# A change to a kernel

A Trainium2 kernel in raw Bass. Each change is traced through the code before it is run; then its result is given, and at the end why.

## The inputs

The reference program's inputs, by name, type and shape:

~~~text
r_ids: int32 [2048, 26]
L0_rec_emb: float32 [125000, 64]
L0_rec_cross_w: float32 [3, 1664]
L0_rec_cross_b: float32 [3, 1664]
L0_rec_w1: float32 [1664, 1024]
L0_rec_b1: float32 [1024]
L0_rec_w2: float32 [1024, 512]
L0_rec_b2: float32 [512]
L0_rec_w3: float32 [512, 256]
L0_rec_b3: float32 [256]
L0_rec_out_w: float32 [1920, 1]
L0_rec_out_b: float32 []
~~~

## The kernel

This version passes the check below.

~~~python
import concourse.bass as bass
from concourse import mybir
from contextlib import ExitStack
def dcn_ranker_kernel(nc, r_ids, emb, cross_w, cross_b, w1, b1, w2, b2, w3, b3, out_w, out_b, out):
    F32 = mybir.dt.float32
    F32R = mybir.dt.float32r
    I32 = mybir.dt.int32
    ALU = mybir.AluOpType
    ACT = mybir.ActivationFunctionType
    P = 128
    B, F = r_ids.shape
    H, E = emb.shape
    D = F * E
    N1, N2, N3 = w1.shape[1], w2.shape[1], w3.shape[1]
    CROSS = cross_w.shape[0]
    TILES = B // P
    K1, K2, K3 = D // P, N1 // P, N2 // P
    VECS = CROSS + 1
    W1C = N1 + VECS
    FPK = P // E
    SIZES = [4, 4, 3, 2]
    NG = len(SIZES)
    GROUPS = [list(range(sum(SIZES[:g]), sum(SIZES[:g + 1]))) for g in range(NG)]
    assert sum(SIZES) == K1
    LAST_SIZES = [4, 4, 2, 1, 1, 1]
    LAST_GROUPS = [list(range(sum(LAST_SIZES[:g]), sum(LAST_SIZES[:g + 1]))) for g in range(len(LAST_SIZES))]
    assert sum(LAST_SIZES) == K1
    def groups(t):
        return LAST_GROUPS if t == TILES - 1 else GROUPS
    FIRST = GROUPS[0][-1] * FPK + FPK
    FINAL = LAST_GROUPS[3][0] * FPK
    assert FIRST % 8 == 0
    def checked(t, f):
        if t == 0 and f < FIRST:
            return False
        return f % 8 == 1 or t == TILES - 1 and f >= FINAL
    def fields(ks):
        return range(ks[0] * FPK, (ks[-1] + 1) * FPK)
    cut = -(-W1C // 3)
    cut += cut % 2
    PIECES = [(0, cut), (cut, W1C - (W1C - cut) // 2), (W1C - (W1C - cut) // 2, W1C)]
    assert all((b - a) % 2 == 0 and 256 <= b - a <= 512 for a, b in PIECES)
    HB = N1 // P // 2
    assert N1 % P == 0 and N2 == 4 * P and N3 <= 512 and NG % 2 == 0 and HB * P <= 512
    STAGE = N1
    W2K, W3K = STAGE // N2, STAGE // N3
    LOADS = [("w1", k, 1) for k in range(K1)]
    LOADS += [("w2", k, W2K) for k in range(0, K2, W2K)]
    LOADS += [("w3", k, W3K) for k in range(0, K3, W3K)]
    SLOTS = 4
    W2_SPLIT = K1 + K2 // W2K
    FREED = [8, 9]
    SLOT = [n % SLOTS if n <= FREED[1] else 2 + n % 2 for n in range(len(LOADS))]
    BEFORE = [max((m for m in range(n) if SLOT[m] == SLOT[n]), default=None) for n in range(len(LOADS))]
    USE = [sum(SLOT[m] == SLOT[n] for m in range(n + 1)) for n in range(len(LOADS))]
    SPLITS = [range(0, 6), range(6, 10), range(10, 13), range(13, len(LOADS))]
    assert GROUPS[1][-1] * P + P == STAGE and FREED == [max(n for n in range(len(LOADS)) if SLOT[n] == i) for i in range(2)]
    assert all(GROUPS[g][-1] < SPLITS[g].stop for g in range(NG))
    ctx = ExitStack()
    with ctx:
        def sb(name, shape, dt=F32):
            return ctx.enter_context(nc.sbuf_tensor(name, shape, dt))
        def pb(name):
            return ctx.enter_context(nc.psum_tensor(name, [P, 512], F32))
        def sem(name):
            return ctx.enter_context(nc.semaphore(name))
        w1_hi, w1_lo = sb("w1_hi", [P, K1, W1C], F32R), sb("w1_lo", [P, K1, W1C], F32R)
        w2_hi, w2_lo = sb("w2_hi", [P, K2, N2], F32R), sb("w2_lo", [P, K2, N2], F32R)
        w3_hi, w3_lo = sb("w3_hi", [P, K3, N3], F32R), sb("w3_lo", [P, K3, N3], F32R)
        stage = sb("stage", [P, SLOTS, STAGE])
        h1, h2, h3 = stage[:, 2, :], stage[:, 3, 0:N2], stage[:, 3, N2:N2 + N3]
        b1_rows, b2_rows, b3_rows = sb("b1_rows", [P, N1]), sb("b2_rows", [P, N2]), sb("b3_rows", [P, N3])
        out_w_rows = sb("out_w_rows", [P, N3])
        out_b_rows = sb("out_b_rows", [P, 1])
        x_raw = sb("x_raw", [P, D])
        assert 2 * STAGE >= D
        x_buf = [x_raw[:, :], stage[:, 0:2, :].rearrange("p s c -> p (s c)")]
        xT_hi, xT_lo = sb("xT_hi", [P, K1, P], F32R), sb("xT_lo", [P, K1, P], F32R)
        h1T_hi, h1T_lo = sb("h1T_hi", [P, K2, P], F32R), sb("h1T_lo", [P, K2, P], F32R)
        h2T_hi, h2T_lo = sb("h2T_hi", [P, K3, P], F32R), sb("h2T_lo", [P, K3, P], F32R)
        end_row = sb("end_row", [P, E])
        ids = sb("ids", [P, TILES * F], I32)
        idx = sb("idx", [P, TILES * F], I32)
        assert 2 * TILES * F <= N1
        clamped, wrap = b1_rows[:, 0:TILES * F], b1_rows[:, TILES * F:2 * TILES * F]
        VR = (2 * CROSS + 1) * K1
        vec_rows = sb("vec_rows", [VR, P])
        vec_cols = sb("vec_cols", [P, VR])
        identity = sb("identity", [P, P])
        ones = sb("ones", [P, P])
        bias_sums = sb("bias_sums", [P, CROSS, K1])
        products = sb("products", [P, K1])
        sums, partials = sb("sums", [P, CROSS]), sb("partials", [P, CROSS])
        consts = sb("consts", [P, CROSS])
        dots = sb("dots", [P, TILES, VECS])
        h3_dots = sb("h3_dots", [P, TILES])
        scale = sb("scale", [P, TILES])
        term = sb("term", [P, TILES])
        logits = sb("logits", [P, TILES])
        result = sb("result", [P, TILES])
        table = sb("table", [P, 1])
        l1_bank = [pb(f"l1_bank{i}") for i in range(3)]
        l2_bank = pb("l2_bank")
        x_bank = [pb(f"x_bank{i}") for i in range(2)]
        h_bank = [pb(f"h_bank{i}") for i in range(2)]
        l3_bank = h_bank[1]
        H1_LAST = [h_bank[0], x_bank[0], h_bank[1], x_bank[1]]
        QB = K2 // len(H1_LAST)
        NH = N2 // 2
        L2_LAST, H2_LAST = [l2_bank, l1_bank[0]], [h_bank[0], x_bank[0]]
        ids_loaded = sem("ids_loaded")
        end_row_loaded = sem("end_row_loaded")
        buf_filled = [sem(f"buf_filled{b}") for b in range(2)]
        vecs_loaded = sem("vecs_loaded")
        rows_loaded = sem("rows_loaded")
        stage_loaded = [sem(f"stage_loaded{i}") for i in range(SLOTS)]
        hi_split = sem("hi_split")
        weights_split = sem("weights_split")
        identity_set = sem("identity_set")
        ones_set = sem("ones_set")
        vecs_transposed = sem("vecs_transposed")
        vec_cols_ready = sem("vec_cols_ready")
        cross_hi_ready = sem("cross_hi_ready")
        cross_ready = sem("cross_ready")
        partials_ready = sem("partials_ready")
        consts_summed = sem("consts_summed")
        consts_ready = sem("consts_ready")
        gathered = [[sem(f"gathered{b}_{g}") for g in range(NG)] for b in range(2)]
        gathered_last = [sem(f"gathered_last{g}") for g in range(len(LAST_GROUPS))]
        idx_ready = sem("idx_ready")
        x_transposed = sem("x_transposed")
        xT_hi_ready = sem("xT_hi_ready")
        xT_ready = sem("xT_ready")
        l1_done = sem("l1_done")
        h1_ready = sem("h1_ready")
        dots_ready = sem("dots_ready")
        h1_transposed = sem("h1_transposed")
        h1T_hi_ready = sem("h1T_hi_ready")
        h1T_ready = sem("h1T_ready")
        l2_done = sem("l2_done")
        h2_ready = sem("h2_ready")
        h2_transposed = sem("h2_transposed")
        h2T_hi_ready = sem("h2T_hi_ready")
        h2T_ready = sem("h2T_ready")
        l3_done = sem("l3_done")
        h3_ready = sem("h3_ready")
        h3_read = sem("h3_read")
        chained = sem("chained")
        logits_ready = sem("logits_ready")
        result_ready = sem("result_ready")
        stored = sem("stored")
        block = ctx.enter_context(nc.Block())
        @block.sync
        def _(sync):
            sync.dma_start(ids[:, :], r_ids.rearrange("(p t) f -> p (t f)", p=P)).then_inc(ids_loaded, 16)
            for n, (name, k, m) in enumerate(LOADS):
                if BEFORE[n] is not None:
                    sync.wait_ge(weights_split, BEFORE[n] + 1)
                src = {"w1": w1, "w2": w2, "w3": w3}[name][k * P:(k + m) * P, :]
                dst = stage[:, SLOT[n], :]
                if m > 1:
                    src = src.rearrange("(m p) c -> p m c", m=m)
                    dst = dst.rearrange("p (m c) -> p m c", m=m)
                sync.dma_start(dst, src).then_inc(stage_loaded[SLOT[n]], 16)
                if n == K1 - 1:
                    sync.wait_ge(idx_ready, 2)
                    for rows, vec in ((b1_rows, b1), (b2_rows, b2), (b3_rows, b3), (out_w_rows, out_w[D:D + N3, 0]), (out_b_rows, out_b)):
                        sync.dma_start(rows[:, :], vec.rearrange("(o n) -> o n", o=1).broadcast_to([P, rows.shape[1]])).then_inc(rows_loaded, 16)
            sync.wait_ge(result_ready, 1)
            sync.dma_start(out[:, 0].rearrange("(p t) -> p t", p=P), result[:, :]).then_inc(stored, 16)
            sync.wait_ge(stored, 16)
        @block.gpsimd
        def _(pool):
            pool.memset(identity[:, :], 0.0).then_inc(identity_set, 1)
            pool.wait_ge(identity_set, 1)
            pool.affine_select(out=identity[:, :], in_=identity[:, :], compare_op=ALU.not_equal, fill=1.0,
                               base=0, pattern=[[-1, P]], channel_multiplier=1).then_inc(identity_set, 1)
            pool.memset(ones[:, :], 1.0).then_inc(ones_set, 1)
            last_id = pool.to_reg(H - 1)
            for t in range(TILES):
                for g, ks in enumerate(groups(t)):
                    if t == 0:
                        pool.wait_ge(idx_ready, 1 if g == 0 else 2)
                    if t > 0 or g > 0:
                        pool.wait_ge(buf_filled[t % 2], NG * (t // 2) + g + t % 2)
                    landed = gathered_last[g] if t == TILES - 1 else gathered[t % 2][g]
                    for f in fields(ks):
                        dst = x_buf[t % 2][:, f * E:(f + 1) * E]
                        rows = bass.IndirectOffsetOnAxis(ap=idx[:, t * F + f:t * F + f + 1], axis=0)
                        if checked(t, f):
                            pool.indirect_dma_start(out=dst, out_offset=None, in_=emb, in_offset=rows,
                                                    bounds_check=last_id, oob_is_err=False).then_inc(landed, 16)
                        else:
                            pool.indirect_dma_start(out=dst, out_offset=None, in_=emb, in_offset=rows).then_inc(landed, 16)
        @block.scalar
        def _(act):
            act.dma_start(vec_rows[0:CROSS * K1, :], cross_w.rearrange("v (k p) -> (v k) p", p=P)).then_inc(vecs_loaded, 16)
            act.dma_start(vec_rows[CROSS * K1:VECS * K1, :],
                          out_w[0:D, 0].rearrange("(k p) -> k p", p=P)).then_inc(vecs_loaded, 16)
            act.dma_start(vec_rows[VECS * K1:VR, :], cross_b.rearrange("v (k p) -> (v k) p", p=P)).then_inc(vecs_loaded, 16)
            act.dma_start(end_row[:, :], emb[H - 1:H, :].broadcast_to([P, E])).then_inc(end_row_loaded, 16)
            act.wait_ge(ones_set, 1)
            act.activation(table[:, :], ones[:, 0:1], ACT.Sigmoid)
            def split_hi(n):
                name, k, m = LOADS[n]
                act.wait_ge(stage_loaded[SLOT[n]], 16 * USE[n])
                dst = {"w1": w1_hi, "w2": w2_hi, "w3": w3_hi}[name][:, k:k + m, 0:STAGE // m]
                src = stage[:, SLOT[n], :].rearrange("p (m c) -> p m c", m=m)
                act.activation(dst, src, ACT.Copy).then_inc(hi_split, 1)
            def fill(t, g):
                fs = [f for f in fields(groups(t)[g]) if checked(t, f)]
                step = fs[1] - fs[0] if len(fs) > 1 else 1
                assert fs == list(range(fs[0], fs[-1] + 1, step))
                act.activation(x_buf[t % 2][:, 0:D].rearrange("p (f e) -> p f e", e=E)[:, fs[0]:fs[-1] + 1:step, :],
                               end_row[:, :].rearrange("p (o e) -> p o e", o=1).broadcast_to([P, len(fs), E]),
                               ACT.Copy).then_inc(buf_filled[t % 2], 1)
            def x_hi(t, g):
                act.wait_ge(x_transposed, NG * t + g + 1)
                ks = groups(t)[g]
                act.activation(xT_hi[:, ks[0]:ks[-1] + 1, :].rearrange("p k b -> p (k b)"),
                               x_bank[g % 2][:, 0:len(ks) * P], ACT.Copy).then_inc(xT_hi_ready, 1)
                if t + 2 < TILES:
                    for i, later in enumerate(groups(t + 2)):
                        if (ks[0] if g else 0) <= later[-1] <= ks[-1]:
                            fill(t + 2, i)
            def h1_hi(t):
                for half in range(2):
                    act.wait_ge(h1_transposed, 2 * t + half + 1)
                    act.activation(h1T_hi[:, half * HB:(half + 1) * HB, :].rearrange("p k b -> p (k b)"),
                                   h_bank[half][:, 0:HB * P], ACT.Relu).then_inc(h1T_hi_ready, 1)
            def h2_hi(t):
                act.wait_ge(h2_transposed, t + 1)
                act.activation(h2T_hi[:, :, :].rearrange("p k b -> p (k b)"), h_bank[0][:, 0:K3 * P],
                               ACT.Relu).then_inc(h2T_hi_ready, 1)
            def h2_hi_last(t):
                for half, bank in enumerate(H2_LAST):
                    act.wait_ge(h2_transposed, t + half + 1)
                    act.activation(h2T_hi[:, half * K3 // 2:(half + 1) * K3 // 2, :].rearrange("p k b -> p (k b)"),
                                   bank[:, 0:NH], ACT.Relu).then_inc(h2T_hi_ready, 1)
            def h1_hi_last(t):
                for q, bank in enumerate(H1_LAST):
                    act.wait_ge(h1_transposed, 2 * t + q + 1)
                    act.activation(h1T_hi[:, q * QB:(q + 1) * QB, :].rearrange("p k b -> p (k b)"),
                                   bank[:, 0:QB * P], ACT.Relu).then_inc(h1T_hi_ready, 1)
            def first_step():
                for g in range(NG):
                    for n in SPLITS[g]:
                        split_hi(n)
                        if n == FREED[0] + 2:
                            act.wait_ge(weights_split, FREED[0] + 1)
                            fill(1, 0)
                            fill(1, 1)
                        if n == FREED[1] + 2:
                            act.wait_ge(weights_split, FREED[1] + 1)
                            fill(1, 2)
                            fill(1, 3)
                    x_hi(0, g)
                h1_hi(0)
            def step(t):
                x_hi(t, 0)
                h2_hi(t - 1)
                x_hi(t, 1)
                x_hi(t, 2)
                x_hi(t, 3)
                h1_hi(t)
            def last_step(t):
                x_hi(t, 0)
                h2_hi(t - 1)
                x_hi(t, 1)
                for g in range(2, len(LAST_GROUPS)):
                    x_hi(t, g)
                h1_hi_last(t)
                h2_hi_last(t)
            act.wait_ge(end_row_loaded, 16)
            for g in range(1, NG):
                fill(0, g)
            act.wait_ge(vecs_transposed, 1)
            act.activation(vec_cols[:, :], h_bank[0][:, 0:VR], ACT.Copy).then_inc(vec_cols_ready, 1)
            act.wait_ge(vec_cols_ready, 1)
            act.activation(w1_hi[:, :, N1:W1C], vec_cols[:, 0:VECS * K1].rearrange("p (v k) -> p k v", v=VECS),
                           ACT.Copy).then_inc(cross_hi_ready, 1)
            first_step()
            for t in range(1, TILES - 1):
                step(t)
            last_step(TILES - 1)
            act.wait_ge(logits_ready, 1)
            act.activation(result[:, :], logits[:, :], ACT.Sigmoid).then_inc(result_ready, 1)
        @block.vector
        def _(dve):
            links = [0]
            def link(instruction):
                links[0] += 1
                instruction.then_inc(chained, 1)
                dve.wait_ge(chained, links[0])
            def split_lo(n):
                name, k, m = LOADS[n]
                dve.wait_ge(hi_split, n + 1)
                hi, lo = {"w1": (w1_hi, w1_lo), "w2": (w2_hi, w2_lo), "w3": (w3_hi, w3_lo)}[name]
                src = stage[:, SLOT[n], :].rearrange("p (m c) -> p m c", m=m)
                dve.tensor_tensor(lo[:, k:k + m, 0:STAGE // m], src, hi[:, k:k + m, 0:STAGE // m].bitcast(F32),
                                  ALU.subtract).then_inc(weights_split, 1)
            def x_lo(t, g):
                dve.wait_ge(xT_hi_ready, NG * t + g + 1)
                ks = groups(t)[g]
                dve.tensor_tensor(xT_lo[:, ks[0]:ks[-1] + 1, :].rearrange("p k b -> p (k b)"), x_bank[g % 2][:, 0:len(ks) * P],
                                  xT_hi[:, ks[0]:ks[-1] + 1, :].rearrange("p k b -> p (k b)").bitcast(F32),
                                  ALU.subtract).then_inc(xT_ready, 1)
            def relu_lo(bank, cols, hi, lo, done):
                dve.scalar_tensor_tensor(out=lo, in0=bank[:, 0:cols], scalar=0.0, in1=hi.bitcast(F32),
                                         op0=ALU.max, op1=ALU.subtract).then_inc(done, 1)
            def l1_out(t):
                for i, ((a, b), bank) in enumerate(zip(PIECES, l1_bank)):
                    e = min(b, N1)
                    dve.wait_ge(l1_done, len(PIECES) * t + i + 1)
                    dve.tensor_tensor(h1[:, a:e], bank[:, 0:e - a], b1_rows[:, a:e], ALU.add).then_inc(h1_ready, 1)
            def dots_out(t):
                a = PIECES[-1][0]
                dve.tensor_copy(dots[:, t, :],
                                l1_bank[-1][:, N1 - a:W1C - a]).then_inc(dots_ready, 1)
            def l2_out(t):
                dve.wait_ge(l2_done, t + 1)
                dve.tensor_tensor(h2[:, :], l2_bank[:, 0:N2], b2_rows[:, :], ALU.add).then_inc(h2_ready, 1)
            def l2_out_last(t):
                for half, bank in enumerate(L2_LAST):
                    dve.wait_ge(l2_done, t + half + 1)
                    part = slice(half * NH, (half + 1) * NH)
                    dve.tensor_tensor(h2[:, part], bank[:, 0:NH], b2_rows[:, part], ALU.add).then_inc(h2_ready, 1)
            def h2_lo_last(t):
                for half, bank in enumerate(H2_LAST):
                    dve.wait_ge(h2T_hi_ready, t + half + 1)
                    part = slice(half * K3 // 2, (half + 1) * K3 // 2)
                    relu_lo(bank, NH, h2T_hi[:, part, :].rearrange("p k b -> p (k b)"),
                            h2T_lo[:, part, :].rearrange("p k b -> p (k b)"), h2T_ready)
            def l3_out(t):
                dve.wait_ge(l3_done, t + 1)
                dve.tensor_tensor(h3[:, :], l3_bank[:, 0:N3], b3_rows[:, :], ALU.add).then_inc(h3_ready, 1)
                dve.wait_ge(h3_ready, t + 1)
                dve.scalar_tensor_tensor(out=h3[:, :], in0=h3[:, :], scalar=0.0, in1=out_w_rows[:, :], op0=ALU.max,
                                         op1=ALU.mult, accum_out=h3_dots[:, t:t + 1]).then_inc(h3_read, 1)
            def h1_lo(t):
                for half in range(2):
                    dve.wait_ge(h1T_hi_ready, 2 * t + half + 1)
                    part = slice(half * HB, (half + 1) * HB)
                    relu_lo(h_bank[half], HB * P, h1T_hi[:, part, :].rearrange("p k b -> p (k b)"),
                            h1T_lo[:, part, :].rearrange("p k b -> p (k b)"), h1T_ready)
            def h1_lo_last(t):
                for q, bank in enumerate(H1_LAST):
                    dve.wait_ge(h1T_hi_ready, 2 * t + q + 1)
                    part = slice(q * QB, (q + 1) * QB)
                    relu_lo(bank, QB * P, h1T_hi[:, part, :].rearrange("p k b -> p (k b)"),
                            h1T_lo[:, part, :].rearrange("p k b -> p (k b)"), h1T_ready)
            def h2_lo(t):
                dve.wait_ge(h2T_hi_ready, t + 1)
                relu_lo(h_bank[0], K3 * P, h2T_hi[:, :, :].rearrange("p k b -> p (k b)"),
                        h2T_lo[:, :, :].rearrange("p k b -> p (k b)"), h2T_ready)
            def cross_consts():
                b = vec_cols[:, VECS * K1:VR].rearrange("p (v k) -> p v k", v=CROSS)
                link(dve.tensor_copy(bias_sums[:, 0, :], b[:, 0, :]))
                for i in range(1, CROSS):
                    link(dve.tensor_tensor(bias_sums[:, i, :], bias_sums[:, i - 1, :], b[:, i, :], ALU.add))
                for i in range(CROSS):
                    link(dve.tensor_tensor_reduce(out=products[:, :], in0=bias_sums[:, i, :],
                                                  in1=vec_cols[:, (i + 1) * K1:(i + 2) * K1], scale=1.0, scalar=0.0,
                                                  op0=ALU.mult, op1=ALU.add, accum_out=sums[:, i:i + 1]))
                dve.tensor_copy(partials[:, :], sums[:, :]).then_inc(partials_ready, 1)
            def cross_logits():
                dve.wait_ge(consts_ready, 1)
                dve.wait_ge(dots_ready, TILES)
                link(dve.tensor_scalar(scale[:, :], dots[:, :, 0], 1.0, None, ALU.add))
                for i in range(1, CROSS):
                    link(dve.tensor_tensor(term[:, :], scale[:, :], dots[:, :, i], ALU.mult))
                    link(dve.scalar_tensor_tensor(out=scale[:, :], in0=term[:, :], scalar=consts[:, i - 1:i],
                                                  in1=scale[:, :], op0=ALU.add, op1=ALU.add))
                link(dve.tensor_tensor(scale[:, :], scale[:, :], dots[:, :, CROSS], ALU.mult))
                link(dve.tensor_scalar(term[:, :], scale[:, :], consts[:, CROSS - 1:CROSS], out_b_rows[:, 0:1], ALU.add, ALU.add))
            def first_step():
                for g in range(NG):
                    for n in SPLITS[g]:
                        split_lo(n)
                    if g == 0:
                        cross_consts()
                    x_lo(0, g)
                dve.wait_ge(consts_summed, 1)
                dve.tensor_copy(consts[:, :], h_bank[1][:, 0:CROSS]).then_inc(consts_ready, 1)
                dve.wait_ge(rows_loaded, 5 * 16)
                dve.wait_ge(weights_split, len(LOADS))
                l1_out(0)
                dots_out(0)
                h1_lo(0)
            def begin(t):
                x_lo(t, 0)
                l2_out(t - 1)
                h2_lo(t - 1)
                l3_out(t - 1)
                x_lo(t, 1)
                x_lo(t, 2)
            def step(t):
                begin(t)
                x_lo(t, 3)
                l1_out(t)
                dots_out(t)
                h1_lo(t)
            def last_step(t):
                begin(t)
                for g in range(3, len(LAST_GROUPS)):
                    x_lo(t, g)
                l1_out(t)
                h1_lo_last(t)
                dots_out(t)
                cross_logits()
                l2_out_last(t)
                h2_lo_last(t)
                l3_out(t)
            def to_indices(a, b):
                c, w = clamped[:, a:b], wrap[:, a:b]
                link(dve.tensor_scalar(c, ids[:, a:b], float(-H), float(H - 1), ALU.max, ALU.min))
                if b > FIRST:
                    last = (TILES - 1) * F + FINAL - a
                    every, given = (x.rearrange("p (t f) -> p t f", f=F)[:, :, 1::8] for x in (clamped, ids[:, :]))
                    link(dve.tensor_scalar(every, given, float(-H), float(H), ALU.max, ALU.min))
                    link(dve.tensor_scalar(c[:, last:], ids[:, a + last:b], float(-H), float(H), ALU.max, ALU.min))
                link(dve.tensor_scalar(w, c, 0.0, float(H), ALU.is_lt, ALU.mult))
                link(dve.tensor_tensor(idx[:, a:b], c, w, ALU.add))
                dve.sem_inc(idx_ready, 1)
            dve.wait_ge(ids_loaded, 16)
            to_indices(0, FIRST)
            to_indices(FIRST, TILES * F)
            dve.wait_ge(cross_hi_ready, 1)
            dve.tensor_tensor(w1_lo[:, :, N1:W1C], vec_cols[:, 0:VECS * K1].rearrange("p (v k) -> p k v", v=VECS),
                              w1_hi[:, :, N1:W1C].bitcast(F32), ALU.subtract).then_inc(cross_ready, 1)
            first_step()
            for t in range(1, TILES - 1):
                step(t)
            last_step(TILES - 1)
            dve.wait_ge(h3_read, TILES)
            dve.tensor_tensor(logits[:, :], term[:, :], h3_dots[:, :], ALU.add).then_inc(logits_ready, 1)
        @block.tensor
        def _(pe):
            def three_passes(bank_of, hi, lo, w_hi, w_lo, k, last_k):
                for n, (x, w) in enumerate(((hi, w_hi), (hi, w_lo), (lo, w_hi))):
                    for bank, a, b in bank_of:
                        done = pe.matmul(bank[:, 0:b - a], x[:, k, :], w[:, k, a:b],
                                         start=(k == 0 and n == 0), stop=(k == last_k and n == 2))
                return done
            def transpose_x(t, g):
                if NG * t + g >= 2:
                    pe.wait_ge(xT_ready, NG * t + g - 1)
                ks = groups(t)[g]
                if t == TILES - 1:
                    pe.wait_ge(gathered_last[g], 16 * len(ks) * FPK)
                else:
                    pe.wait_ge(gathered[t % 2][g], 16 * len(ks) * FPK * (t // 2 + 1))
                for i, k in enumerate(ks):
                    done = pe.transpose(x_bank[g % 2][:, i * P:(i + 1) * P], x_buf[t % 2][:, k * P:(k + 1) * P], identity[:, :])
                done.then_inc(x_transposed, 1)
            def l1(t, g, part=slice(None), first=False):
                ks = groups(t)[g][part]
                if ks[0] == 0 and t > 0:
                    pe.wait_ge(dots_ready, t)
                pe.wait_ge(xT_ready, NG * t + g + 1)
                for k in ks:
                    if first:
                        pe.wait_ge(weights_split, k + 1)
                    if k < K1 - 1:
                        three_passes([(l1_bank[i], a, b) for i, (a, b) in enumerate(PIECES)],
                                     xT_hi, xT_lo, w1_hi, w1_lo, k, K1 - 1)
                    else:
                        for i, (a, b) in enumerate(PIECES):
                            three_passes([(l1_bank[i], a, b)], xT_hi, xT_lo, w1_hi, w1_lo, k, K1 - 1).then_inc(l1_done, 1)
            def h1_chunks(t, bank, ks):
                for i, k in enumerate(ks):
                    piece = next(n for n, (a, b) in enumerate(PIECES) if (k + 1) * P <= b)
                    pe.wait_ge(h1_ready, len(PIECES) * t + piece + 1)
                    done = pe.transpose(bank[:, i * P:(i + 1) * P], h1[:, k * P:(k + 1) * P], identity[:, :])
                done.then_inc(h1_transposed, 1)
            def transpose_h1(t):
                for half in range(2):
                    if half == 1 and t > 0:
                        pe.wait_ge(h3_ready, t)
                    h1_chunks(t, h_bank[half], range(half * HB, (half + 1) * HB))
            def transpose_h1_last(t):
                pe.wait_ge(h3_ready, t)
                for q, bank in enumerate(H1_LAST):
                    h1_chunks(t, bank, range(q * QB, (q + 1) * QB))
            def l2(t, ks):
                pe.wait_ge(h1T_ready, 2 * t + 1 + ks[-1] // HB)
                for k in ks:
                    done = three_passes([(l2_bank, 0, N2)], h1T_hi, h1T_lo, w2_hi, w2_lo, k, K2 - 1)
                if ks[-1] == K2 - 1:
                    done.then_inc(l2_done, 1)
            def l2_last(t):
                for q in range(len(H1_LAST)):
                    pe.wait_ge(h1T_ready, 2 * t + 1 + q)
                    ks = range(q * QB, (q + 1) * QB)
                    order = [(k, half) for k in ks for half in range(2)] if ks[-1] < K2 - 1 else \
                        [(k, half) for half in range(2) for k in ks]
                    for k, half in order:
                        for n, (x, w) in enumerate(((h1T_hi, w2_hi), (h1T_hi, w2_lo), (h1T_lo, w2_hi))):
                            done = pe.matmul(L2_LAST[half][:, 0:NH], x[:, k, :], w[:, k, half * NH:(half + 1) * NH],
                                             start=(k == 0 and n == 0), stop=(k == K2 - 1 and n == 2))
                        if k == K2 - 1:
                            done.then_inc(l2_done, 1)
            def transpose_h2(t):
                pe.wait_ge(h2_ready, t + 1)
                for i in range(K3):
                    done = pe.transpose(h_bank[0][:, i * P:(i + 1) * P], h2[:, i * P:(i + 1) * P], identity[:, :])
                done.then_inc(h2_transposed, 1)
            def transpose_h2_last(t):
                for half, bank in enumerate(H2_LAST):
                    pe.wait_ge(h2_ready, t + half + 1)
                    for i in range(K3 // 2):
                        k = half * K3 // 2 + i
                        done = pe.transpose(bank[:, i * P:(i + 1) * P], h2[:, k * P:(k + 1) * P], identity[:, :])
                    done.then_inc(h2_transposed, 1)
            def l3(t, halves=1):
                for half in range(halves):
                    pe.wait_ge(h2T_ready, t + half + 1)
                    for k in range(half * K3 // halves, (half + 1) * K3 // halves):
                        done = three_passes([(l3_bank, 0, N3)], h2T_hi, h2T_lo, w3_hi, w3_lo, k, K3 - 1)
                done.then_inc(l3_done, 1)
            BODY, LAST = slice(0, -1), slice(-1, None)
            def first_step():
                transpose_x(0, 0)
                for g in range(NG):
                    l1(0, g, BODY, first=True)
                    if g < NG - 1:
                        transpose_x(0, g + 1)
                    l1(0, g, LAST, first=True)
                pe.wait_ge(ones_set, 1)
                pe.wait_ge(partials_ready, 1)
                pe.matmul(h_bank[1][:, 0:CROSS], ones[:, :], partials[:, :], start=True, stop=True).then_inc(consts_summed, 1)
                pe.wait_ge(consts_ready, 1)
                transpose_h1(0)
                pe.wait_ge(weights_split, W2_SPLIT)
                l2(0, range(0, HB))
            def begin(t):
                transpose_x(t, 0)
                l2(t - 1, range(HB, K2))
                l1(t, 0, slice(0, 1))
                transpose_h2(t - 1)
                l1(t, 0, slice(1, -1))
                l3(t - 1)
                transpose_x(t, 1)
                l1(t, 0, LAST)
                l1(t, 1, BODY)
                transpose_x(t, 2)
                l1(t, 1, LAST)
            def step(t):
                begin(t)
                l1(t, 2, BODY)
                transpose_x(t, 3)
                l1(t, 2, LAST)
                l1(t, 3)
                transpose_h1(t)
                l2(t, range(0, HB))
            def last_step(t):
                begin(t)
                for g in range(3, len(LAST_GROUPS)):
                    transpose_x(t, g)
                    l1(t, g - 1)
                l1(t, len(LAST_GROUPS) - 1)
                transpose_h1_last(t)
                l2_last(t)
                transpose_h2_last(t)
                l3(t, halves=2)
            pe.wait_ge(identity_set, 2)
            pe.wait_ge(vecs_loaded, 3 * 16)
            pe.transpose(h_bank[0][:, 0:VR], vec_rows[:, :], identity[0:VR, 0:VR]).then_inc(vecs_transposed, 1)
            pe.wait_ge(cross_ready, 1)
            first_step()
            for t in range(1, TILES - 1):
                step(t)
            last_step(TILES - 1)
_INS = ["r_ids", "L0_rec_emb", "L0_rec_cross_w", "L0_rec_cross_b", "L0_rec_w1", "L0_rec_b1", "L0_rec_w2", "L0_rec_b2",
        "L0_rec_w3", "L0_rec_b3", "L0_rec_out_w", "L0_rec_out_b"]
def kernel(**inputs):
    import numpy as _np
    import concourse.bacc as _bacc
    from concourse import mybir as _mybir
    from concourse.bass_utils import run_bass_kernel_spmd as _run
    nc = _bacc.Bacc("TRN2", target_bir_lowering=False, num_devices=1)
    arrays, args = {}, []
    for name in _INS:
        a = _np.ascontiguousarray(inputs[name])
        if a.ndim == 0:
            a = a.reshape(1)
        arrays[f"in_{name}"] = a
        args.append(nc.dram_tensor(f"in_{name}", a.shape, _mybir.dt.from_np(a.dtype), kind="ExternalInput").ap())
    rows = inputs["r_ids"].shape[0]
    args.append(nc.dram_tensor("out_0", (rows, 1), _mybir.dt.float32, kind="ExternalOutput").ap())
    dcn_ranker_kernel(nc, *args)
    r = _run(nc, [arrays], core_ids=[0])
    return r.results[0]["out_0"]
~~~

## The check

Each version is built for the chip and then run in the instruction-level simulator with its race detector on. The run must end, and the outputs must be finite and agree with the reference within bounds. A version can fail by a data race, a semaphore race, a deadlock, NaN or inf, wrong values, a read of memory that it has not written, or a refusal by the build. The simulator fills memory that was never written with NaN and refuses most reads of bytes that still belong to an earlier tile. The race detector takes semaphore waits and drains, with what follows from them, as order. Queue order serves between TensorE's matmuls and transposes, except in the row-tile case below; on another engine it does not order a compute instruction's write after an earlier compute instruction's read, whatever the distance. It also counts as data races, when nothing orders them, two engines on one PSUM bank and 32-partition quadrant, reads included; two matmuls from different row tiles of one tiling mode into one bank and quadrant; and two Pool instructions in which different Q7 cores both read or both write the same 16 partitions, the cores being counted from each operand's start partition. A wait on an engine's compute instruction covers its earlier compute instructions. Most reads of SBUF or PSUM bytes last written under another tensor's name are refused, padding included.

## Change 1, to the kernel above

~~~diff
--- before.py
+++ after.py
@@ -31,8 +31,8 @@
     FINAL = LAST_GROUPS[3][0] * FPK
     assert FIRST % 8 == 0
     def checked(t, f):
-        if t == 0 and f < FIRST:
-            return False
+        if t == 0:
+            return f >= FIRST
         return f % 8 == 1 or t == TILES - 1 and f >= FINAL
     def fields(ks):
         return range(ks[0] * FPK, (ks[-1] + 1) * FPK)
@@ -42,19 +42,13 @@
     assert all((b - a) % 2 == 0 and 256 <= b - a <= 512 for a, b in PIECES)
     HB = N1 // P // 2
     assert N1 % P == 0 and N2 == 4 * P and N3 <= 512 and NG % 2 == 0 and HB * P <= 512
-    STAGE = N1
-    W2K, W3K = STAGE // N2, STAGE // N3
+    WIDTH = N1
+    W2K, W3K = WIDTH // N2, WIDTH // N3
     LOADS = [("w1", k, 1) for k in range(K1)]
     LOADS += [("w2", k, W2K) for k in range(0, K2, W2K)]
     LOADS += [("w3", k, W3K) for k in range(0, K3, W3K)]
-    SLOTS = 4
-    W2_SPLIT = K1 + K2 // W2K
-    FREED = [8, 9]
-    SLOT = [n % SLOTS if n <= FREED[1] else 2 + n % 2 for n in range(len(LOADS))]
-    BEFORE = [max((m for m in range(n) if SLOT[m] == SLOT[n]), default=None) for n in range(len(LOADS))]
-    USE = [sum(SLOT[m] == SLOT[n] for m in range(n + 1)) for n in range(len(LOADS))]
-    SPLITS = [range(0, 6), range(6, 10), range(10, 13), range(13, len(LOADS))]
-    assert GROUPS[1][-1] * P + P == STAGE and FREED == [max(n for n in range(len(LOADS)) if SLOT[n] == i) for i in range(2)]
+    SPLITS = [range(0, 6), range(6, 10), range(10, 13), range(13, 15)]
+    LATE = range(15, len(LOADS))
     assert all(GROUPS[g][-1] < SPLITS[g].stop for g in range(NG))
     ctx = ExitStack()
     with ctx:
@@ -64,17 +58,16 @@
             return ctx.enter_context(nc.psum_tensor(name, [P, 512], F32))
         def sem(name):
             return ctx.enter_context(nc.semaphore(name))
-        w1_hi, w1_lo = sb("w1_hi", [P, K1, W1C], F32R), sb("w1_lo", [P, K1, W1C], F32R)
-        w2_hi, w2_lo = sb("w2_hi", [P, K2, N2], F32R), sb("w2_lo", [P, K2, N2], F32R)
-        w3_hi, w3_lo = sb("w3_hi", [P, K3, N3], F32R), sb("w3_lo", [P, K3, N3], F32R)
-        stage = sb("stage", [P, SLOTS, STAGE])
-        h1, h2, h3 = stage[:, 2, :], stage[:, 3, 0:N2], stage[:, 3, N2:N2 + N3]
+        with nc.sbuf_tensor("w1_raw", [P, K1, W1C], F32) as w1_raw, nc.sbuf_tensor("w2_raw", [P, K2, N2], F32) as w2_raw, \
+                nc.sbuf_tensor("w3_raw", [P, K3, N3], F32) as w3_raw:
+            pass
+        w1_lo, w2_lo, w3_lo = sb("w1_lo", [P, K1, W1C], F32R), sb("w2_lo", [P, K2, N2], F32R), sb("w3_lo", [P, K3, N3], F32R)
+        w1_hi, w2_hi, w3_hi = sb("w1_hi", [P, K1, W1C], F32R), sb("w2_hi", [P, K2, N2], F32R), sb("w3_hi", [P, K3, N3], F32R)
+        h1, h2, h3 = sb("h1", [P, N1]), sb("h2", [P, N2]), sb("h3", [P, N3])
         b1_rows, b2_rows, b3_rows = sb("b1_rows", [P, N1]), sb("b2_rows", [P, N2]), sb("b3_rows", [P, N3])
         out_w_rows = sb("out_w_rows", [P, N3])
         out_b_rows = sb("out_b_rows", [P, 1])
-        x_raw = sb("x_raw", [P, D])
-        assert 2 * STAGE >= D
-        x_buf = [x_raw[:, :], stage[:, 0:2, :].rearrange("p s c -> p (s c)")]
+        x_buf = [sb(f"x_raw{b}", [P, D]) for b in range(2)]
         xT_hi, xT_lo = sb("xT_hi", [P, K1, P], F32R), sb("xT_lo", [P, K1, P], F32R)
         h1T_hi, h1T_lo = sb("h1T_hi", [P, K2, P], F32R), sb("h1T_lo", [P, K2, P], F32R)
         h2T_hi, h2T_lo = sb("h2T_hi", [P, K3, P], F32R), sb("h2T_lo", [P, K3, P], F32R)
@@ -108,12 +101,26 @@
         QB = K2 // len(H1_LAST)
         NH = N2 // 2
         L2_LAST, H2_LAST = [l2_bank, l1_bank[0]], [h_bank[0], x_bank[0]]
+        HI_BANK = [l2_bank, h_bank[1], h_bank[0]]
+        HALF = WIDTH // 2
+        def parts(n):
+            name, k, m = LOADS[n]
+            of = {"w1": (w1_raw, w1_hi, w1_lo), "w2": (w2_raw, w2_hi, w2_lo), "w3": (w3_raw, w3_hi, w3_lo)}[name]
+            return [w[:, k:k + m, 0:WIDTH // m] for w in of]
+        def half_of(part, i):
+            m = part.shape[1]
+            return part[:, :, i * HALF:(i + 1) * HALF] if m == 1 else part[:, i * m // 2:(i + 1) * m // 2, :]
+        def like(bank, part):
+            return bank[:, 0:HALF].rearrange("p (m c) -> p m c", m=part.shape[1])
+        def splits_done(n):
+            return 2 * min(n + 1, LATE[0]) + max(0, n + 1 - LATE[0])
         ids_loaded = sem("ids_loaded")
         end_row_loaded = sem("end_row_loaded")
         buf_filled = [sem(f"buf_filled{b}") for b in range(2)]
         vecs_loaded = sem("vecs_loaded")
         rows_loaded = sem("rows_loaded")
-        stage_loaded = [sem(f"stage_loaded{i}") for i in range(SLOTS)]
+        weights_loaded = [sem(f"weights_loaded{n}") for n in range(len(LOADS))]
+        hi_staged = sem("hi_staged")
         hi_split = sem("hi_split")
         weights_split = sem("weights_split")
         identity_set = sem("identity_set")
@@ -154,14 +161,8 @@
         def _(sync):
             sync.dma_start(ids[:, :], r_ids.rearrange("(p t) f -> p (t f)", p=P)).then_inc(ids_loaded, 16)
             for n, (name, k, m) in enumerate(LOADS):
-                if BEFORE[n] is not None:
-                    sync.wait_ge(weights_split, BEFORE[n] + 1)
-                src = {"w1": w1, "w2": w2, "w3": w3}[name][k * P:(k + m) * P, :]
-                dst = stage[:, SLOT[n], :]
-                if m > 1:
-                    src = src.rearrange("(m p) c -> p m c", m=m)
-                    dst = dst.rearrange("p (m c) -> p m c", m=m)
-                sync.dma_start(dst, src).then_inc(stage_loaded[SLOT[n]], 16)
+                src = {"w1": w1, "w2": w2, "w3": w3}[name][k * P:(k + m) * P, :].rearrange("(m p) c -> p m c", m=m)
+                sync.dma_start(parts(n)[0], src).then_inc(weights_loaded[n], 16)
                 if n == K1 - 1:
                     sync.wait_ge(idx_ready, 2)
                     for rows, vec in ((b1_rows, b1), (b2_rows, b2), (b3_rows, b3), (out_w_rows, out_w[D:D + N3, 0]), (out_b_rows, out_b)):
@@ -202,16 +203,23 @@
             act.wait_ge(ones_set, 1)
             act.activation(table[:, :], ones[:, 0:1], ACT.Sigmoid)
             def split_hi(n):
-                name, k, m = LOADS[n]
-                act.wait_ge(stage_loaded[SLOT[n]], 16 * USE[n])
-                dst = {"w1": w1_hi, "w2": w2_hi, "w3": w3_hi}[name][:, k:k + m, 0:STAGE // m]
-                src = stage[:, SLOT[n], :].rearrange("p (m c) -> p m c", m=m)
-                act.activation(dst, src, ACT.Copy).then_inc(hi_split, 1)
+                raw, hi, _ = parts(n)
+                act.wait_ge(weights_loaded[n], 16)
+                act.activation(hi, raw, ACT.Copy).then_inc(hi_split, 1)
+                if n in LATE:
+                    return
+                act.wait_ge(hi_split, n + 1)
+                for i in range(2):
+                    place = 2 * n + i
+                    if place >= len(HI_BANK):
+                        act.wait_ge(weights_split, place - len(HI_BANK) + 1)
+                    half = half_of(hi, i)
+                    act.activation(like(HI_BANK[place % len(HI_BANK)], half), half.bitcast(F32), ACT.Copy).then_inc(hi_staged, 1)
             def fill(t, g):
                 fs = [f for f in fields(groups(t)[g]) if checked(t, f)]
                 step = fs[1] - fs[0] if len(fs) > 1 else 1
                 assert fs == list(range(fs[0], fs[-1] + 1, step))
-                act.activation(x_buf[t % 2][:, 0:D].rearrange("p (f e) -> p f e", e=E)[:, fs[0]:fs[-1] + 1:step, :],
+                act.activation(x_buf[t % 2][:, :].rearrange("p (f e) -> p f e", e=E)[:, fs[0]:fs[-1] + 1:step, :],
                                end_row[:, :].rearrange("p (o e) -> p o e", o=1).broadcast_to([P, len(fs), E]),
                                ACT.Copy).then_inc(buf_filled[t % 2], 1)
             def x_hi(t, g):
@@ -246,16 +254,13 @@
                 for g in range(NG):
                     for n in SPLITS[g]:
                         split_hi(n)
-                        if n == FREED[0] + 2:
-                            act.wait_ge(weights_split, FREED[0] + 1)
-                            fill(1, 0)
-                            fill(1, 1)
-                        if n == FREED[1] + 2:
-                            act.wait_ge(weights_split, FREED[1] + 1)
-                            fill(1, 2)
-                            fill(1, 3)
+                        if n == 1:
+                            cross_hi()
+                            fills()
                     x_hi(0, g)
                 h1_hi(0)
+                for n in LATE:
+                    split_hi(n)
             def step(t):
                 x_hi(t, 0)
                 h2_hi(t - 1)
@@ -271,14 +276,18 @@
                     x_hi(t, g)
                 h1_hi_last(t)
                 h2_hi_last(t)
-            act.wait_ge(end_row_loaded, 16)
-            for g in range(1, NG):
-                fill(0, g)
-            act.wait_ge(vecs_transposed, 1)
-            act.activation(vec_cols[:, :], h_bank[0][:, 0:VR], ACT.Copy).then_inc(vec_cols_ready, 1)
-            act.wait_ge(vec_cols_ready, 1)
-            act.activation(w1_hi[:, :, N1:W1C], vec_cols[:, 0:VECS * K1].rearrange("p (v k) -> p k v", v=VECS),
-                           ACT.Copy).then_inc(cross_hi_ready, 1)
+            def cross_hi():
+                act.wait_ge(vecs_transposed, 1)
+                act.activation(vec_cols[:, :], h_bank[0][:, 0:VR], ACT.Copy).then_inc(vec_cols_ready, 1)
+                act.wait_ge(vec_cols_ready, 1)
+                act.activation(w1_hi[:, :, N1:W1C], vec_cols[:, 0:VECS * K1].rearrange("p (v k) -> p k v", v=VECS),
+                               ACT.Copy).then_inc(cross_hi_ready, 1)
+            def fills():
+                act.wait_ge(end_row_loaded, 16)
+                for t in range(2):
+                    for g in range(NG):
+                        if t > 0 or g > 0:
+                            fill(t, g)
             first_step()
             for t in range(1, TILES - 1):
                 step(t)
@@ -293,12 +302,17 @@
                 instruction.then_inc(chained, 1)
                 dve.wait_ge(chained, links[0])
             def split_lo(n):
-                name, k, m = LOADS[n]
-                dve.wait_ge(hi_split, n + 1)
-                hi, lo = {"w1": (w1_hi, w1_lo), "w2": (w2_hi, w2_lo), "w3": (w3_hi, w3_lo)}[name]
-                src = stage[:, SLOT[n], :].rearrange("p (m c) -> p m c", m=m)
-                dve.tensor_tensor(lo[:, k:k + m, 0:STAGE // m], src, hi[:, k:k + m, 0:STAGE // m].bitcast(F32),
-                                  ALU.subtract).then_inc(weights_split, 1)
+                raw, hi, lo = parts(n)
+                if n in LATE:
+                    dve.wait_ge(hi_split, n + 1)
+                    dve.tensor_tensor(lo, raw, hi.bitcast(F32), ALU.subtract).then_inc(weights_split, 1)
+                    return
+                for i in range(2):
+                    place = 2 * n + i
+                    dve.wait_ge(hi_staged, place + 1)
+                    half = half_of(raw, i)
+                    dve.tensor_tensor(half_of(lo, i), half, like(HI_BANK[place % len(HI_BANK)], half),
+                                      ALU.subtract).then_inc(weights_split, 1)
             def x_lo(t, g):
                 dve.wait_ge(xT_hi_ready, NG * t + g + 1)
                 ks = groups(t)[g]
@@ -383,10 +397,11 @@
                 dve.wait_ge(consts_summed, 1)
                 dve.tensor_copy(consts[:, :], h_bank[1][:, 0:CROSS]).then_inc(consts_ready, 1)
                 dve.wait_ge(rows_loaded, 5 * 16)
-                dve.wait_ge(weights_split, len(LOADS))
                 l1_out(0)
                 dots_out(0)
                 h1_lo(0)
+                for n in LATE:
+                    split_lo(n)
             def begin(t):
                 x_lo(t, 0)
                 l2_out(t - 1)
@@ -416,6 +431,7 @@
                 link(dve.tensor_scalar(c, ids[:, a:b], float(-H), float(H - 1), ALU.max, ALU.min))
                 if b > FIRST:
                     last = (TILES - 1) * F + FINAL - a
+                    link(dve.tensor_scalar(c[:, 0:F - a], ids[:, a:F], float(-H), float(H), ALU.max, ALU.min))
                     every, given = (x.rearrange("p (t f) -> p t f", f=F)[:, :, 1::8] for x in (clamped, ids[:, :]))
                     link(dve.tensor_scalar(every, given, float(-H), float(H), ALU.max, ALU.min))
                     link(dve.tensor_scalar(c[:, last:], ids[:, a + last:b], float(-H), float(H), ALU.max, ALU.min))
@@ -460,7 +476,8 @@
                 pe.wait_ge(xT_ready, NG * t + g + 1)
                 for k in ks:
                     if first:
-                        pe.wait_ge(weights_split, k + 1)
+                        pe.wait_ge(weights_split, splits_done(k))
+                        pe.wait_ge(hi_split, k + 1)
                     if k < K1 - 1:
                         three_passes([(l1_bank[i], a, b) for i, (a, b) in enumerate(PIECES)],
                                      xT_hi, xT_lo, w1_hi, w1_lo, k, K1 - 1)
@@ -484,6 +501,10 @@
                     h1_chunks(t, bank, range(q * QB, (q + 1) * QB))
             def l2(t, ks):
                 pe.wait_ge(h1T_ready, 2 * t + 1 + ks[-1] // HB)
+                if t == 0:
+                    last = LOADS.index(("w2", ks[-1] // W2K * W2K, W2K))
+                    pe.wait_ge(weights_split, splits_done(last))
+                    pe.wait_ge(hi_split, last + 1)
                 for k in ks:
                     done = three_passes([(l2_bank, 0, N2)], h1T_hi, h1T_lo, w2_hi, w2_lo, k, K2 - 1)
                 if ks[-1] == K2 - 1:
@@ -513,6 +534,9 @@
                         done = pe.transpose(bank[:, i * P:(i + 1) * P], h2[:, k * P:(k + 1) * P], identity[:, :])
                     done.then_inc(h2_transposed, 1)
             def l3(t, halves=1):
+                if t == 0:
+                    pe.wait_ge(weights_split, splits_done(len(LOADS) - 1))
+                    pe.wait_ge(hi_split, len(LOADS))
                 for half in range(halves):
                     pe.wait_ge(h2T_ready, t + half + 1)
                     for k in range(half * K3 // halves, (half + 1) * K3 // halves):
@@ -528,10 +552,10 @@
                     l1(0, g, LAST, first=True)
                 pe.wait_ge(ones_set, 1)
                 pe.wait_ge(partials_ready, 1)
+                pe.wait_ge(weights_split, splits_done(LATE[0] - 1))
                 pe.matmul(h_bank[1][:, 0:CROSS], ones[:, :], partials[:, :], start=True, stop=True).then_inc(consts_summed, 1)
                 pe.wait_ge(consts_ready, 1)
                 transpose_h1(0)
-                pe.wait_ge(weights_split, W2_SPLIT)
                 l2(0, range(0, HB))
             def begin(t):
                 transpose_x(t, 0)
~~~

### Trace

1. The hunks, in order.
- `checked`: tile 0 now has every field f >= FIRST checked.
- `STAGE`, `SLOTS`, `SLOT`, `BEFORE` and `USE` go. `WIDTH`, new `SPLITS` and `LATE` come.
- The `stage` buffer goes. `w*_raw` are opened and released, then `w*_lo` are allocated, then `w*_hi`. h1, h2, h3 and both x_raw get their own tensors.
- New `HI_BANK = [l2_bank, h_bank[1], h_bank[0]]`, and helpers `parts`, `half_of`, `like`, `splits_done`.
- New semaphores: one `weights_loaded` per load, and `hi_staged`.
- Sync: the loads have no slot waits.
- ACT: `split_hi` also copies halves of hi into PSUM. `cross_hi()` and `fills()` move inside `first_step`, after n == 1. The LATE splits follow `h1_hi(0)`.
- DVE: `split_lo` reads hi from PSUM. The wait on all weight splits is removed, and the LATE splits follow `h1_lo(0)`. `to_indices` has one more clamp.
- PE: new waits in `l1`, `l2`, `l3`, and before the matmul into h_bank[1].

2. Sizes. `GROUPS[1][-1] * P + P == STAGE` in the old code gives N1 = 8 * 128 = 1024. So K1 = 13, K2 = 8, N2 = 512, K3 = 4, HALF = 512. W2K = 2 gives four w2 loads, n = 13..16, and the w3 loads start at 17. `SPLITS` covers 0..14. LATE begins at 15, with w2 chunks 4..7 and w3. HALF * 4 bytes is 2048, exactly one bank.

3. Space. `stage` took 4 * 1024 * 4 = 16384 bytes per partition. In its place come h1 4096, h2 2048, h3 N3 * 4 (at most 2048), and a second x_raw of 1664 * 4 = 6656, at most 14848 together. The raw weights are released before lo is opened. The total does not grow.

4. Do raw and lo share bytes safely? They have the same shapes in the same order, with only `pass` inside the `with`, so w1_raw lies where w1_lo does. The DMA writes columns 0:1024 under the raw name. ACT reads raw, then DVE reads a raw half and writes the same lo half. Half 1 of raw is still raw when half 1 is read. The cross columns N1:W1C of w1_lo are written only under the lo name, and no raw DMA touches them. PE waits `splits_done(k)` = 2(k+1) for an early chunk. This closes on the matching halves, provided the allocator reuses the addresses; its code is not printed.

5. The ACT stream at the start. After `act.wait_ge(ones_set, 1)` comes `first_step()`, so `split_hi(0)` runs first. It waits weights_loaded[0] >= 16, writes hi and waits hi_split >= 1. Place 0 goes to l2_bank and place 1 to h_bank[1]. Both are below `len(HI_BANK)` = 3, so there is no wait. Nothing else has used those banks yet.

6. Next comes `split_hi(1)`. For i = 0, place = 2 and `HI_BANK[2]` is h_bank[0]. Since 2 >= 3 is false, there is no wait, and ACT writes columns 0:512 of h_bank[0].

7. Who else holds h_bank[0] then? PE starts with `pe.transpose(h_bank[0][:, 0:VR], vec_rows...)`, after identity_set >= 2 and vecs_loaded >= 48, and increments vecs_transposed. Its reader is `cross_hi()`, called under `if n == 1:` after `split_hi(1)` has returned. The old code waited `vecs_transposed` before any split.

8. Does anything order ACT's place 2 after PE's transpose? Before place 2, ACT has waited on ones_set (Pool), weights_loaded[0] and [1] (DMAs from SP) and hi_split (its own). None of these carries a PE increment, and the SP queue waits on no PE semaphore before those loads. In the other direction, PE waits only on Pool and the vector DMAs that ACT issued before the splits. Neither write is ordered with the other. Both hit bank h_bank[0] in shared quadrants and overlapping columns 0:VR. The Trainium skill's PSUM page asks that PSUM be semaphore-guarded by bank and quadrant when engines differ. This is a data race, whatever the relative timing, and it can also destroy the transposed vectors before they are read.

9. The same call continues with i = 1, place = 3, so ACT executes `act.wait_ge(weights_split, 1)`. Who supplies it? Only DVE's `split_lo(0)`, in DVE `first_step()`. Before that DVE has `dve.wait_ge(cross_hi_ready, 1)`, which the diff leaves in place. cross_hi_ready comes from ACT's `cross_hi()`, after `split_hi(1)`. So ACT waits for DVE and DVE waits for ACT. PE stands at `cross_ready`, which DVE also owes. This is a real cycle on every schedule.

10. Which is met first? PE's transpose depends only on Pool's identity and three small DMAs. ACT's place 2 depends only on `ones_set`, the first two weight loads and ACT's own `hi_split`, and precedes the blocked wait in its queue. Neither is behind the cycle, so both execute. The unordered pair is complete when the later of the two is issued, and the simulator stalls only when nothing else can proceed. Pool's tile 0 gathers can still be running then, with group 0 needing only idx_ready >= 1.

11. Remaining places. A middle trip, n = 7: places 14 and 15 need weights_split >= 12 and 13, the readers of places 11 and 12 in the same banks, so reuse is closed. The last early load, n = 14, gives places 28 and 29, needing 26 and 27. The matmul into h_bank[1] waits `splits_done(14)` = 30, so staging has ended. LATE subtractions read two SBUF operands at full partitions, which is legal.

12. Index clamp. `c[:, 0:F - a]` for a = FIRST covers tile 0's fields from FIRST to F, which matches the new `checked`. The fills for tile 0 groups 1..3 and tile 1 groups 0..3 match Pool's buf_filled counts, 1..3 and 1..4. Nothing else fails here.

13. Weighing. Two faults stand, both certain: the unordered PE and ACT writes to h_bank[0], and the ACT/DVE cycle just behind. The bank conflict arises from instructions that both run before the stall, so the race detector should meet it first. If the detector reported only after a finished run, the deadlock would be the outcome instead. The forecast is a data race in PSUM, with deadlock as the close alternative.

Verdict before the run: it fails with a data race (chance of passing: 2 in 100).

### Result

The version failed with a data race.

~~~text
PsumBankConflict: PSUM bank conflict (core 0): Activation WRITE(h_bank0) and the earlier PE WRITE(h_bank0) both use PSUM bank 6, partitions 0-31, and nothing orders them: the earlier instruction is PE instruction #1 and engine Activation is only synchronized with PE instructions through #0.
Prior Instruction I-2236 :  PE Matmult wait:S[vecs_loaded]>=48 out=[dt.float32@h_bank0_set:[[512, 128], [1, 91]]] in=[dt.float32@identity_set:[[128, 91], [1, 91]], dt.float32@vec_rows_set:[[128, 91], [1, 128]]] start_tensor_calc=True stop_tensor_calc=True is_transpose=True tile_size=(128, 128) tile_position=(0, 0)  update:S[vecs_transposed]++1
Current Instruction I-1257 : ACT Activation wait:S[hi_split]>=2 out=[dt.float32@h_bank0_set:[[512, 128], [1, 512]]] in=[dt.float32@w1_hi_set+1028:[[13364, 128], [1, 512]], 0, 1, 0] func=ActivationFunctionType.Copy  update:S[hi_staged]++1
~~~

## Trying a fix

Steps 6 to 8 found this: ACT's place 2, the `hi_staged` write from `w1_hi_set+1028`, meets PE's `vecs_transposed` write in `h_bank0`, bank 6. The repair must put `cross_hi()` before `split_hi(1)`, which also cures the deadlock in step 9; split 0 keeps its early start.

~~~diff
--- before.py
+++ after.py
@@ -255,5 +255,5 @@
                     for n in SPLITS[g]:
                         split_hi(n)
-                        if n == 1:
+                        if n == 0:
                             cross_hi()
                             fills()
~~~

Split 0 uses only `l2_bank` and `h_bank[1]` and waits for no DVE count. `cross_hi()` then waits for PE and for its own read, so place 2 is ordered after both. `cross_hi_ready` releases DVE before place 3 needs `weights_split` 1. Fill counts and allocations stay the same. What remains is the untested reuse of the raw bytes under the lo names, and anything later in the run; both look closed. Chance of passing: 86 in 100.

The patched version passed the check.

The run confirms that the bank conflict is gone and that ACT and DVE no longer block each other; it was not run on a chip. The patch cures both. The cause's "must put `cross_hi()` before `split_hi(1)`" is too strong: only the staging copies of load 1 have to follow it. `fills()` moved along needlessly and could stay under `n == 1`; split 1 gives up its start ahead of PE's transpose.

## Why change 1 failed

The deciding rule, which the message states, is that two engines' accesses to one PSUM bank and shared partitions need an order. In the original kernel `act.wait_ge(vecs_transposed, 1)` stood before `first_step()`, and no split wrote to PSUM.

The Trainium skill's PSUM page says that overlap there raises `PSUM_COLLISION` and damages data. Without overlap, a staged write after the transpose still replaces its columns before `cross_hi()` reads them. The wait cycle behind it would stop a chip too (not run).

The trace in hindsight. Steps 6 to 8 decided it and hold, and the message names the pair that they found. Recounted: place 3 waits `weights_split` >= 1, places 28 and 29 wait 26 and 27, and `splits_done(14)` is 30.

Step 9's cycle follows from the failing code, but the run stopped earlier, so it was not shown. The patched version lacks it, since `cross_hi()` comes before place 3. The result bears out step 10 and settles the doubt in step 13: the race is reported first. Step 4 leaned on the unprinted allocator; the passing run, which keeps those lines, supports it in the simulator.

To carry over. When a change sends new staging copies through a PSUM bank that another engine uses at start-up, find the first use of each bank in the rotation and check that waits order it against the other engine's use, whichever goes first, and that the earlier data is read before it is replaced. A reuse wait that skips the first round gives no cover there.
